# A change to a kernel

A Trainium2 kernel in raw Bass. Each change is traced through the code before it is run; then its result is given, and at the end why.

## The inputs

From the reference program:

~~~python
kernel_name = 'mk_xattn_ffn_d1_seqx_r2_4e2d91'
~~~

The reference program's inputs, by name, type and shape:

~~~text
x: float32 [8, 512, 2048]
ctx_4096: float32 [8, 512, 2048]
L0_xattn_Wt: float32 [512, 512]
L0_xattn_Wp: float32 [512, 512]
L0_xattn_Wg: float32 [512, 512]
L0_xattn_Wz: float32 [512, 64]
L0_xattn_gn_w: float32 [512]
L0_xattn_gn_b: float32 [512]
L0_ffn_up: float32 [16, 128, 512]
L0_ffn_down: float32 [16, 512, 128]
L0_ffn_perm: int32 [2048]
~~~

## The kernel

This version passes the check below. Parts that the changes do not touch are left out, as marked.

~~~python
from collections import Counter, defaultdict
from contextlib import ExitStack
import concourse.bass as bass
from concourse import mybir
F32 = mybir.dt.float32
F32R = mybir.dt.float32r
I32 = mybir.dt.int32
U32 = mybir.dt.uint32
ALU = mybir.AluOpType
ACT = mybir.ActivationFunctionType
AXIS = mybir.AxisListType
B = 8
C = 512
D = 2048
P = 128
NT = C // P
W = 512
NQ = D // W
ND = D // P
NM = 4
# ... lines 21 to 33 stand in the diff
S_LOAD = (-13, -10, -7, -2.8, -1, 3.2, 4.8, 6.8)
YHEADS = {1: (8, 9), 2: (4, 5, 6, 7)}
S_FIRST = ((-5.9, -4.9, -3.9, -2.9), (-9.9, -7.9, -5.9, -3.9))
S_LATE = {4: 2.55, 5: 2.8, 6: 3.3, 7: 4.4}
def units(i):
# ... lines 39 to 42 left out
    half = [8 * (i % 2) + h for h in range(8)]
    if i == 2:
        half = half[6:] + half[:6]
    ws = [(h, [i - 2, i - 1]) for h in half]
    if i == B - 1:
        rest = [8 * ((i + 1) % 2) + h for h in range(8)]
# ... lines 49 to 55 stand in the diff
        self.at = {}
    def up(self, signal, *key, sem=None, by=1):
        sem = sem or signal
        assert (signal, *key) not in self.at, (signal, key)
        self.n[sem] += by
        self.at[(signal, *key)] = (sem, self.n[sem])
        return (sem, self.n[sem])
    def dma(self, signal, *key, sem=None, count=1):
        return self.up(signal, *key, sem=sem, by=16 * count)
def plan():
    n = Counts()
    at, order, free, slot = n.at, [], {}, {}
# ... lines 68 to 70 left out
    def put(t, stage, *a):
        tasks.append((t, len(tasks), stage, a))
    def take(*buffers):
        return [t for k in buffers for t in held.pop(k, [])]
    def give(token, *buffers):
        for k in buffers:
            held[k].append(token)
    def ring(what, size):
        k = nxt[what] % size
        nxt[what] += 1
        return k
# ... lines 82 to 91 left out
    def load_s(i, j):
# ... lines 93 to 96 left out
        n.dma("s", i, j, sem=f"raw{k}", count=2)
# ... lines 98 to 115 left out
    def load_x(i, ct):
        free["x", i, ct] = take(("X", ct))
        n.dma("x", i, ct, sem=f"xin{ct}")
# ... lines 119 to 143 left out
    def y_lo(i, q):
# ... lines 145 to 166 left out
    def spread_sum(i):
        free["sb", i] = take(("FB", SBT))
        n.dma("sb", i, sem="sbt")
# ... lines 170 to 209 left out
    def load_wpl(i):
        u = parts(i)[1]
        free["wpll", i] = take(("R", u, 0), ("R", u, 1))
        n.dma("wpll", i)
        order.append(("load_wpl", i))
# ... lines 215 to 222 stand in the diff
            n.dma("wg", i, sem="wgl")
        order.append(("load_wg", i))
    def keep_wg():
        n.dma("wgk", count=2)
        order.append(("keep_wg",))
    def v_mm(i, ot):
        free["v", i, ot] = take(("PP", ot // 2, ot % 2))
        t = n.up("vmm", i, ot)
        if ot == blocks(i) - 1:
            u = parts(i)[1]
            give(t, ("HX",), ("R", 0, 0), ("R", 0, 1))
            give(t, *([("R", u, 0), ("R", u, 1)] if i else [("G", 0), ("G", 1)]))
        order.append(("v_mm", i, ot))
    def v_att(i, ot):
        if ot == 0:
            free["att", i] = take(("att",))
# ... lines 239 to 245 stand in the diff
        n.dma("ab", r, count=2)
        order.append(("load_ab", r))
    def ab_hi(r):
        free["abh", r] = take(("HX",))
# ... lines 250 to 257 left out
    def m_mm(r, e):
        free["mm", r, e] = take(*banks(2), *banks(3))
        t = n.up("mmm", r, e)
        if e:
            give(t, ("HX",), ("G", 0), ("G", 1))
        order.append(("m_mm", r, e))
    def m_ev(r, e, pr):
        free["mst", r, e, pr] = take(*[("FB", k) for k in STAGE[e, pr]])
# ... lines 266 to 310 stand in the diff
    def g_bank(i):
        return (3, 1) if i == 0 else (1, 1)
    def g_mean_mm(i):
        free["gm", i] = take(("PP", *g_bank(i)))
        give(n.up("gmm", i, 0), ("att",), *([("half",)] if i >= LOCAL else []))
# ... lines 316 to 320 left out
    def g_var_mm(i):
        n.up("gmm", i, 1)
        order.append(("g_var_mm", i))
    def g_var_a(i):
# ... lines 325 to 327 left out
    def g_root(i):
# ... lines 329 to 331 left out
    def g_var_b(i):
# ... lines 333 to 337 left out
    def mean_x1(i):
# ... lines 339 to 387 left out
    def xln2(i, ct, half=None):
# ... lines 389 to 412 left out
    def load_raw(h):
        sem = f"rh{h}" if h in YHEADS[1] + YHEADS[2] else f"rw{h % 2}"
# ... lines 415 to 444 left out
    def g_lo(f, b):
# ... lines 446 to 479 left out
    def scatter(f, b, h):
        k = slot["fb", f]
        give(n.dma("sc", f, sem=f"sc{k}"), ("FB", k))
# ... lines 483 to 499 left out
    def load_wp():
        k = slot["wp"] = ring("raw", NRAW)
        free["wp"] = take(("raw", k))
        n.dma("wp", sem=f"raw{k}")
# ... lines 504 to 514 left out
        for pr in range(2):
# ... lines 516 to 533 left out
    for pr in range(2):
        put(10.5 + 0.1 * pr, fold_hi, pr)
        put(10.7 + 0.1 * pr, fold_lo, pr)
    for k, h in enumerate((10, 11, 12, 13, 14, 15, 0, 1, 2, 3)):
        t = 17 + 1.8 * k
        put(t, load_raw, h)
# ... lines 540 to 546 stand in the diff
    kept = []
    for i in range(B):
        s0 = base[i]
        nb = blocks(i)
        local = i >= LOCAL
        y0, v0, f0 = s0 + 16, s0 + 32, s0 + 32 + nb
        first = i == 0
# ... lines 554 to 569 left out
        for q in range(NQ):
            for ct in range(NT):
                t = s0 + 6 + 2.1 * ct + 0.4 * q + (1.9 if ct == 3 else 0)
                t = 10.4 + 1.4 * ct + 0.22 * q if first else s0 + 11 + 2.1 * ct + 0.5 * q if i == 1 else t
                put(t, bn_x, i, ct, q)
        if first:
            for ct in range(NT):
                put(5.4 + 1.7 * ct, load_x, i, ct)
        put(y0 + 2.2 + late, aggr_x, i)
# ... lines 579 to 588 stand in the diff
                put(y0 - 1.5 + 2.4 * q + 0.5 * ct + 2 * late, add_c, i, q, ct)
        put(y0 + 5.8 + late, sum_c, i)
        put(y0 + 5.9 + late, store_sum, i)
        put(y0 + (7.1 if local else 7.6 + late), spread_sum, i)
        for c1 in range(NT):
# ... lines 594 to 617 stand in the diff
            for e in range(2):
                put(s0 + 8.4 + 1.2 * e, m_mm, r, e)
                for pr in range(2):
                    t = s0 + 8.8 + 1.2 * (e + pr * e) + 0.05 * pr
# ... lines 622 to 631 left out
        if i:
            put(s0 + 12.5 if i > LOCAL else y0 + 1, load_wph, i)
            put(y0 + 12.1, load_wpl, i)
        for ot in range(nb):
# ... lines 636 to 657 stand in the diff
        put(e + 0.9, shift_x1, i)
        put(e + 1.8, turn_sd, i)
        put(e + 1.9, store_sd, i)
        put(f0 + 43 if last else f0 + 29.5 if i == 0 else e + 5, spread_sd, i)
        for ct in range(NT):
            for half in range(2 if last else 0):
# ... lines 664 to 676 left out
        for g, (b, h, x) in enumerate(gs):
            lead = f0 + 2 * g
            tg = max(lead - 6.5, v0 - 1)
            if i == 1 and g < 3:
                tg = v0 - 3.6 + 0.1 * g
            elif g == 0:
                tg = y0 + 7.9 if i == 2 else v0 - 3
            elif 1 < i < B - 1 and g == 1:
# ... lines 685 to 691 stand in the diff
                left = 2 * end - kk
                tu = f0 + (kk - 1 if kk else -1)
                td = f0 + kk + 1.5
                if left < 3:
                    td = f0 + 2 * end + (-0.5 * left if last else (1.5, 0)[left - 1])
# ... lines 697 to 716 left out
    for t, _, stage, a in sorted(tasks, key=lambda t: t[:2]):
# ... lines 718 to 721 left out
class Passed:
    def __init__(self, engine, sems):
        self.engine, self.sems, self.seen = engine, sems, {}
    def wait_ge(self, sem, value):
        if self.seen.get(sem, 0) < value:
            self.seen[sem] = value
            self.engine.wait_ge(self.sems[sem], value)
# ... lines 729 to 731 left out
def build_in(nc, ctx, x, cx, xT, cT, Wt, WpT, Wg, WpS, WgS, WzT, gnw, gnb, up, down, perm, outs):
    def sb(name, shape, dt=F32):
        return ctx.enter_context(nc.sbuf_tensor(name, shape, dt))
    def f32(ap):
        return ap.bitcast(F32)
    order, at, free, slot, total = plan()
    S = {name: ctx.enter_context(nc.semaphore("s_" + name)) for name in total}
    PP = [ctx.enter_context(nc.psum_tensor(f"PP{k}", [P, 2, 512], F32)) for k in range(4)]
# ... lines 740 to 742 left out
    HX = sb("HX", [P, 4, 512], F32R)
    RAW = [sb(f"RAW{k}", [P, 4, 512]) for k in range(NRAW)]
# ... lines 745 to 748 left out
    FB = sb("FB", [P, NFB, 512])
    SMM = sb("SMM", [P, 4, 512])
    SM = [SMM[:, 2 * k:2 * k + 2, :].rearrange("p a n -> p (a n)").rearrange("p (r k c) -> p k r c", r=4, k=2)
# ... lines 752 to 760 stand in the diff
    gb = sb("gb", [P, NT])
    half = sb("half", [P, 2, NT])
# ... lines 763 to 770 left out
    rs = sb("rs", [P, 3, NT])
# ... lines 772 to 781 left out
    gm = sb("gm", [P, 2, NT])
    sm = sb("sm", [P, 6, NT])
# ... lines 784 to 790 stand in the diff
    vq_d = nc.dram_tensor("vq_scratch", [B, 4, 2, P], F32, kind="Internal")
    def cols(k):
# ... lines 793 to 798 left out
    def s_bank(c1):
        return PP[c1 // 2][:, c1 % 2, :]
# ... lines 801 to 805 left out
    def h_tile(f, p, lo):
        name, *k = slot["h", f, p]
        if name == "HX":
            return HX[:, 2 * lo:2 * lo + 2, :]
        return R[k[0]][:, 4 * k[1] + 2 * lo:4 * k[1] + 2 * lo + 2, :]
    def rows_of(f):
        return FB[:, slot["fb", f], :]
    def w_tile(w):
        return R[2][:, 4 * (w - 2):4 * (w - 2) + 4, :] if w in (2, 3) else WW[w % 2]
# ... lines 815 to 823 stand in the diff
        name, k = slot["tb", i, q][0]
        t = FB[:, 0:4, :] if name == "FB" else SMM[:] if name == "SM" else RAW[k][:]
# ... lines 826 to 832 left out
    def tensor(eng):
        pe = Passed(eng, S)
        for stage, *a in order:
# ... lines 836 to 904 left out
            elif stage == "g_mean_mm":
                i = a[0]
                for t in free["gm", i]:
                    pe.wait_ge(*t)
                pe.wait_ge(*at["avg", 3])
                pe.wait_ge(*at["mvy", i, NT])
# ... lines 911 to 919 stand in the diff
                pe.wait_ge(*at["gst", i, "sum"])
                eng.matmul(g_bank(i)[:, 8:12], avg[:], sm[:, 2, :], start=True, stop=True).then_inc(S["gmm"], 1)
# ... lines 922 to 927 left out
                g, wt, pp = G[f % 2], w_tile(w), PP[slot["up", f, p]]
# ... lines 929 to 952 left out
    def scalar(eng):
        act = Passed(eng, S)
        for stage, *a in order:
            if stage == "fold_hi":
                pr = a[0]
                act.wait_ge(*at["wc", pr])
                eng.copy(WC[:, 0, 2 * pr:2 * pr + 2, :], PP[2 + pr][:]).then_inc(S["wch"], 1)
            elif stage == "ab_hi":
                r = a[0]
                act.wait_ge(*at["ab", r])
                for t in free["abh", r]:
                    act.wait_ge(*t)
                eng.copy(HX[:], FB[:, 2:6, :]).then_inc(S["abh"], 1)
            elif stage == "m_ev":
# ... lines 967 to 971 left out
                eng.copy(FB[:, k:k + 2, :], PP[2 + pr][:]).then_inc(S["mev"], 1)
            elif stage == "wp_hi":
                act.wait_ge(*at["wp",])
                eng.copy(HX[:], RAW[slot["wp"]][:]).then_inc(S["wph"], 1)
# ... lines 976 to 981 left out
            elif stage == "y_hi":
# ... lines 983 to 986 left out
                eng.copy(R[slot["y", i, q]][:, 0:4, :], RAW[slot["c", i, q]][:]).then_inc(S["yhi"], 1)
            elif stage == "row_c":
# ... lines 989 to 995 left out
                eng.activation(FB[:, CJ, :], RAW[slot["c", i, q]][:, ct, :], ACT.Identity, scale=1.0,
                               accum_out=sxc[:, ct, q:q + 1]).then_inc(S["cs"], 1)
            elif stage == "y_ev":
# ... lines 999 to 1002 left out
                eng.copy(Z[:, 2 * pr:2 * pr + 2, cols(q)], PP[2 + pr][:]).then_inc(S["yev"], 1)
            elif stage == "s_evh":
                i, c1 = a
                act.wait_ge(*at["sfix", i, c1])
                act.wait_ge(*at["rs1", i])
                if c1 == 0:
                    for t in free["sev", i]:
# ... lines 1010 to 1030 stand in the diff
                cs = slice(hf * 1024, (hf + 1) * 1024)
                act.wait_ge(*at["nm1", i, 1])
                act.wait_ge(*at["x1", i, ct, hf])
# ... lines 1034 to 1042 left out
                eng.activation(junk, Z[:, ct, cs], ACT.Square, bias=nm1[:, 1, ct:ct + 1], scale=1.0,
                               accum_out=sq[:, ct, hf:hf + 1]).then_inc(S["sq"], 1)
            elif stage == "xln2":
                i, ct, half = a
# ... lines 1047 to 1050 left out
                eng.activation(Z[:, ct, cs], Z[:, ct, cs], ACT.Identity, bias=nm2[:, ct:ct + 1],
                               scale=rs[:, 1, ct:ct + 1]).then_inc(S["xln2"], 1)
# ... lines 1053 to 1066 left out
    def vector(eng):
        dve = Passed(eng, S)
        for stage, *a in order:
            if stage == "constants":
                eng.memset(half[:, 0, :], -0.5).then_inc(S["half"], 1)
                eng.memset(half[:, 1, :], 0.5).then_inc(S["half"], 1)
# ... lines 1073 to 1076 left out
                eng.memset(every[:], 1.0 / 64).then_inc(S["avg"], 1)
# ... lines 1078 to 1080 left out
            elif stage == "ab_lo":
# ... lines 1082 to 1085 left out
                eng.tensor_tensor(HX[64:128, 0:2, :], FB[64:128, 2:4, :], f32(HX[64:128, 0:2, :]),
                                  ALU.subtract).then_inc(S["abl"], 1)
                eng.tensor_tensor(GG[:, 2:4, :], FB[:, 4:6, :], f32(HX[:, 2:4, :]),
                                  ALU.subtract).then_inc(S["abl"], 1)
# ... lines 1090 to 1110 stand in the diff
                dve.wait_ge(*at["wch", pr])
                eng.tensor_tensor(WC[:, 1, 2 * pr:2 * pr + 2, :], PP[2 + pr][:],
                                  f32(WC[:, 0, 2 * pr:2 * pr + 2, :]), ALU.subtract).then_inc(S["wcl"], 1)
# ... lines 1114 to 1117 left out
            elif stage == "aggr_x":
# ... lines 1119 to 1127 left out
                eng.tensor_scalar(nmu[:], mv1[:, :, 0], -1.0, None, ALU.mult).then_inc(S["nmu"], 1)
# ... lines 1129 to 1139 left out
            elif stage == "add_c" and a[0] == 0:
# ... lines 1141 to 1143 left out
                eng.tensor_tensor(X[:, ct, cols(q)], X[:, ct, cols(q)], RAW[slot["c", i, q]][:, ct, :],
                                  ALU.add).then_inc(S["xc"], 1)
            elif stage == "sum_c":
# ... lines 1147 to 1154 left out
                eng.tensor_reduce(colc[:, 0:NT], sxc[:], AXIS.X, ALU.add).then_inc(S["sst"], 1)
# ... lines 1156 to 1159 left out
                eng.scalar_tensor_tensor(out=scol[:], in0=mv1[:, :, 0], scalar=float(D), in1=colc[:, 0:NT],
                                         op0=ALU.mult, op1=ALU.add).then_inc(S["sst"], 1)
            elif stage == "s_fix":
# ... lines 1163 to 1166 left out
                bank = s_bank(c1)
                eng.scalar_tensor_tensor(out=bank, in0=FB[:, SBT, :],
                                         scalar=nmu[:, c1:c1 + 1], in1=bank, op0=ALU.mult,
                                         op1=ALU.add).then_inc(S["sfix"], 1)
# ... lines 1171 to 1178 stand in the diff
            elif stage == "bn_y":
                i, q, ot = a
                dve.wait_ge(*at["yev", i, q, ot // 2])
# ... lines 1182 to 1193 left out
            elif stage == "v_att":
                i, ot = a
                dve.wait_ge(*at["vmm", i, ot])
                dve.wait_ge(*at["wg", i])
# ... lines 1198 to 1201 left out
                eng.tensor_tensor_reduce(out=bank, in0=bank, in1=wg_tile(i, ot), scale=1.0,
                                         scalar=0.0, op0=ALU.mult, op1=ALU.add,
                                         accum_out=am[:, 0, ot:ot + 1]).then_inc(S["att"], 1)
            elif stage == "g_mean":
                i = a[0]
                gst = S["gst"]
                dve.wait_ge(*at["gmm", i, 0])
# ... lines 1209 to 1216 stand in the diff
                dve.wait_ge(*at["gst", i, "square"])
                eng.tensor_tensor(sm[:, 2, :], sm[:, 1, :], mvy[:, :, 1], ALU.add).then_inc(gst, 1)
                if i >= LOCAL:
                    dve.wait_ge(*at["gst", i, "high"])
                eng.tensor_scalar(sm[:, 3, :], gm[:, 0, :], 64.0, None, ALU.mult).then_inc(gst, 1)
            elif stage == "g_var_a":
                i = a[0]
                gst = S["gst"]
                dve.wait_ge(*at["gmm", i, 1])
                dve.wait_ge(*at["gst", i, "att"])
                eng.tensor_tensor(sm[:, 4, :], g_bank(i)[:, 8:12], sm[:, 3, :], ALU.mult).then_inc(gst, 1)
                dve.wait_ge(*at["gst", i, "va"])
                eng.tensor_tensor(sm[:, 4, :], sm[:, 4, :], sm[:, 3, :], ALU.mult).then_inc(gst, 1)
            elif stage == "g_var_b":
                i = a[0]
                gst = S["gst"]
                dve.wait_ge(*at["gpw", i, 1])
                eng.tensor_tensor(sm[:, 0, :], rs[:, 2, :], sm[:, 3, :], ALU.mult).then_inc(gst, 1)
                dve.wait_ge(*at["gst", i, "r"])
# ... lines 1236 to 1238 left out
                eng.tensor_tensor(sm[:, 5, :], sm[:, 0, :], gw[:], ALU.mult).then_inc(gst, 1)
                dve.wait_ge(*at["gst", i, "A"])
                eng.tensor_tensor(sm[:, 1, :], gm[:, 1, :], sm[:, 5, :], ALU.mult).then_inc(gst, 1)
                dve.wait_ge(*at["gst", i, "mA"])
# ... lines 1243 to 1245 left out
                eng.tensor_tensor(bc[:], gb[:], sm[:, 1, :], ALU.subtract).then_inc(gst, 1)
            elif stage == "mean_x1":
                i = a[0]
                dve.wait_ge(*at["gst", i, "A"])
                for t in free["nm1", i]:
                    dve.wait_ge(*t)
                eng.tensor_tensor(nm1[:, 0, :], sm[:, 5, :], mvy[:, :, 0], ALU.mult).then_inc(S["nm1"], 1)
                dve.wait_ge(*at["nm1", i, 0])
                eng.scalar_tensor_tensor(out=nm1[:, 1, :], in0=scol[:], scalar=-1.0 / D, in1=nm1[:, 0, :],
                                         op0=ALU.mult, op1=ALU.subtract).then_inc(S["nm1"], 1)
            elif stage == "x1_piece":
                i, ct, hf = a
                cs = slice(hf * 1024, (hf + 1) * 1024)
                dve.wait_ge(*at["gst", i, "A"])
                dve.wait_ge(*at["yev", i, NQ - 1, ct // 2])
                dve.wait_ge(*at["xc", i, NQ - 1, ct])
                eng.scalar_tensor_tensor(out=Z[:, ct, cs], in0=Z[:, ct, cs], scalar=sm[:, 5, ct:ct + 1],
                                         in1=X[:, ct, cs], op0=ALU.mult, op1=ALU.add).then_inc(S["x1"], 1)
            elif stage == "sum_sq":
# ... lines 1265 to 1268 left out
                eng.tensor_reduce(vr[:], sq[:], AXIS.X, ALU.add).then_inc(S["vr"], 1)
            elif stage == "shift_x1":
# ... lines 1271 to 1275 left out
                eng.tensor_tensor(nm2[:], nm1[:, 1, :], rs[:, 1, :], ALU.mult).then_inc(S["nm2"], 1)
# ... lines 1277 to 1279 left out
                dve.wait_ge(*at["gst", i, "bc"])
# ... lines 1281 to 1304 left out
                eng.tensor_tensor(h_tile(f, p, 1), PP[slot["up", f, p]][:], f32(h_tile(f, p, 0)),
                                  ALU.subtract).then_inc(S["hlo"], 1)
            elif stage == "add_r":
# ... lines 1308 to 1310 left out
                eng.tensor_tensor(rows_of(f), PP[1][:, f % 2, :], rows_of(f),
                                  ALU.add).then_inc(S["rr"], 1)
    def gpsimd(eng):
        pool = Passed(eng, S)
        for stage, *a in order:
            if stage == "wp_lo":
                pool.wait_ge(*at["wph",])
                eng.tensor_tensor(GG[:], RAW[slot["wp"]][:], f32(HX[:]), ALU.subtract).then_inc(S["wpl"], 1)
# ... lines 1319 to 1343 left out
            elif stage == "root_x":
                i = a[0]
                pool.wait_ge(*at["mv1", i, NT - 1])
                eng.tensor_scalar(ve[:, 0, :], mv1[:, :, 1], EPS, None, ALU.add).then_inc(S["ve1"], 1)
                pool.wait_ge(*at["ve1", i])
                pool.wait_ge(*at["half", 1])
                for t in free["rs1", i]:
                    pool.wait_ge(*t)
                eng.tensor_tensor(rs[:, 0, :], ve[:, 0, :], half[:, 0, :], ALU.pow).then_inc(S["rs1"], 1)
            elif stage == "root_x1":
                i = a[0]
                pool.wait_ge(*at["vr", i])
                eng.tensor_scalar(ve[:, 1, :], vr[:], 1.0 / D, EPS, ALU.mult, ALU.add).then_inc(S["rs2"], 1)
# ... lines 1357 to 1359 left out
                eng.tensor_tensor(rs[:, 1, :], ve[:, 1, :], half[:, 0, :], ALU.pow).then_inc(S["rs2"], 1)
# ... lines 1361 to 1363 left out
                eng.tensor_tensor(sd[:, 0, :], ve[:, 1, :], half[:, 1, :], ALU.pow).then_inc(S["rs2"], 1)
            elif stage == "g_root":
                i = a[0]
                pool.wait_ge(*at["gst", i, "vaa"])
                eng.tensor_scalar(ve[:, 2, :], sm[:, 4, :], EPS, None, ALU.add).then_inc(S["gpw"], 1)
                pool.wait_ge(*at["gpw", i, 0])
                eng.tensor_tensor(rs[:, 2, :], ve[:, 2, :], half[:, 0, :], ALU.pow).then_inc(S["gpw"], 1)
# ... lines 1371 to 1379 left out
            elif stage == "add_c" and a[0]:
                i, q, ct = a
                pool.wait_ge(*at["c", i, q])
                pool.wait_ge(*at["x", i, ct])
# ... lines 1384 to 1395 stand in the diff
                pool.wait_ge(*at["glo", f])
                pool.wait_ge(*at["sdmb", b])
                rows = rows_of(f).rearrange("p (r c) -> p r c", r=4)
                eng.tensor_tensor(rows, rows, SM[b % 2][:, 0],
                                  ALU.mult).then_inc(S["rmul"], 1)
                pool.wait_ge(*at["rmul", f])
                eng.tensor_tensor(rows, rows, SM[b % 2][:, 1],
                                  ALU.add).then_inc(S["radd"], 1)
# ... lines 1404 to 1408 left out
    def sync(eng):
        sp = Passed(eng, S)
        for stage, *a in order:
            if stage == "load_setup":
                eng.dma_start(Z[:, :, 0:C], Wt.rearrange("(t p) c -> p t c", p=P)).then_inc(S["wt"], 16)
                sp.wait_ge(*at["bd0",])
# ... lines 1415 to 1420 left out
            elif stage == "load_wp":
                for t in free["wp"]:
                    sp.wait_ge(*t)
                eng.dma_start(RAW[slot["wp"]][:], WpT.rearrange("(t p) o -> p t o", p=P)).then_inc(
                    S[f"raw{slot['wp']}"], 16)
            elif stage == "keep_wp":
                sp.wait_ge(*at["wph",])
                sp.wait_ge(*at["wpl",])
                eng.dma_start(wp_d[:, 0:4, :], f32(HX[:])).then_inc(S["wpk"], 16)
                eng.dma_start(wp_d[:, 4:8, :], f32(GG[:])).then_inc(S["wpk"], 16)
            elif stage == "load_s":
                i, j = a
                k = slot["s", i, j]
                for t in free["s", i, j]:
                    sp.wait_ge(*t)
                rows = slice(256 * j, 256 * (j + 1))
                if (i, j) == (0, 0):
                    for t, sem in enumerate((S["sfirst"], S[f"raw{k}"])):
                        for e, src in enumerate((xT, cT)):
                            eng.dma_start(RAW[k][:, 2 * e + t, :],
                                          src[i, rows, :].rearrange("(p t) c -> p t c", t=2)[:, t, :]).then_inc(sem, 16)
                    continue
                eng.dma_start(RAW[k][:, 0:2, :], xT[i, rows, :].rearrange("(p t) c -> p t c", t=2)).then_inc(
                    S[f"raw{k}"], 16)
                eng.dma_start(RAW[k][:, 2:4, :], cT[i, rows, :].rearrange("(p t) c -> p t c", t=2)).then_inc(
                    S[f"raw{k}"], 16)
            elif stage == "load_x":
                i, ct = a
                for t in free["x", i, ct]:
                    sp.wait_ge(*t)
                eng.dma_start(X[:, ct, :], x[i, part(ct), :]).then_inc(S[f"xin{ct}"], 16)
            elif stage == "load_c":
                i, q = a
                k = slot["c", i, q]
                for t in free["c", i, q]:
                    sp.wait_ge(*t)
                eng.dma_start(RAW[k][:], cx[i, :, cols(q)].rearrange("(t p) d -> p t d", p=P)).then_inc(
                    S[f"raw{k}"], 16)
            elif stage == "store_x":
                i, q = a
                sp.wait_ge(*at["tr", i, q, NT - 1])
                for r in range(4):
                    eng.dma_start(xg_rows(i, q, r), tb_part(i, q, r)).then_inc(S[f"xg{q}"], 16)
            elif stage == "load_wg":
# ... lines 1465 to 1471 stand in the diff
                    eng.dma_start(f32(HX[:, :, 256:512]), wg_d[:, :, :]).then_inc(S["wgl"], 16)
                    continue
# ... lines 1474 to 1503 stand in the diff
                sp.wait_ge(*at["wpk",])
                nc1 = blocks(a[0]) * P
                eng.dma_start(f32(HX[:, :, 0:nc1]), wp_d[:, 0:4, 0:nc1]).then_inc(S["wphl"], 16)
            elif stage == "load_wpl":
                for t in free["wpll", a[0]]:
                    sp.wait_ge(*t)
                sp.wait_ge(*at["wpk",])
                nc1 = blocks(a[0]) * P
                eng.dma_start(f32(wpl_unit(a[0])[:, 0:4, 0:nc1]), wp_d[:, 4:8, 0:nc1]).then_inc(S["wpll"], 16)
            elif stage == "load_w":
                w, h, j = a
                for t in free["w", w, j]:
                    sp.wait_ge(*t)
                sp.wait_ge(*at["wk", h])
                eng.dma_start(f32(w_tile(w)[:, 2 * j:2 * j + 2, :]), w_d[h, :, 2 * j:2 * j + 2, :]).then_inc(
                    S[f"w{w if w in (2, 3) else w % 2}{j}"], 16)
            elif stage == "store_sum":
                i = a[0]
                sp.wait_ge(*at["sst", i, "row"])
# ... lines 1523 to 1525 left out
            elif stage == "spread_sum":
                i = a[0]
                sp.wait_ge(*at["vs", i])
                for t in free["sb", i]:
                    sp.wait_ge(*t)
                eng.dma_start(FB[:, SBT, :], vs_d[i].partition_broadcast(P)).then_inc(S["sbt"], 16)
            elif stage == "store_sd":
                i = a[0]
                sp.wait_ge(*at["tsd", i])
# ... lines 1535 to 1537 left out
            elif stage == "spread_sd":
                i = a[0]
                sp.wait_ge(*at["vq", i])
                for t in free["sm", i]:
                    sp.wait_ge(*t)
# ... lines 1543 to 1555 left out
def kernel(x, ctx_4096, L0_xattn_Wt, L0_xattn_Wp, L0_xattn_Wg, L0_xattn_Wz, L0_xattn_gn_w, L0_xattn_gn_b,
# ... lines 1557 to 1563 left out
    ins = {
        "x": x, "cx": ctx_4096, "xT": np.asarray(x).transpose(0, 2, 1), "cT": np.asarray(ctx_4096).transpose(0, 2, 1),
        "Wt": L0_xattn_Wt, "WpT": np.asarray(L0_xattn_Wp).T, "Wg": L0_xattn_Wg,
        "WpS": twice(L0_xattn_Wp), "WgS": twice(L0_xattn_Wg),
        "WzT": np.asarray(L0_xattn_Wz).reshape(8, 64, 64).transpose(0, 2, 1),
# ... lines 1569 to 1575 stand in the diff
        arrays["in_" + name] = a
        args.append(nc.dram_tensor("in_" + name, a.shape, mybir.dt.from_np(a.dtype), kind="ExternalInput").ap())
    args.append([nc.dram_tensor(f"out_{b}", (2048, 512), F32, kind="ExternalOutput").ap() for b in range(8)])
# ... lines 1579 to 1583 left out
~~~

## The check

Each version is built for the chip and then run in the instruction-level simulator with its race detector on. The run must end, and the outputs must be finite and agree with the reference within bounds. A version can fail by a data race, a semaphore race, a deadlock, NaN or inf, wrong values, a read of memory that it has not written, or a refusal by the build. The simulator fills memory that was never written with NaN and refuses most reads of bytes that still belong to an earlier tile.

## Change 1, to the kernel above

~~~diff
--- before.py
+++ after.py
@@ -21,13 +21,11 @@
 EPS = 1e-5
 NRAW = 3
 NFB = 6
-TURN = [(15.9, 19.0, 22.3, 25.5)] + [(13.5, 17.7, 22.8, 30.65)] + [(13.5, 17.7, 22.2, 27.8)] * 5
+TURN = [(15.9, 19.0, 22.3, 25.5)] + [(13.5, 17.7, 22.8, 30.65)] + [(13.5, 17.7, 22.2, 27.8)] + [(13.5, 18.8, 22.6, 27.8)] * 4
 SBT = 5
 CJ = 4
 UPS = (0, 2, 3)
 LOCAL = 3
-GP = (0, 1)
-GD = (2, 3)
 STAGE = {(0, 0): (0, 1), (0, 1): (2, 3), (1, 0): (4, 5), (1, 1): (0, 1)}
 S_EARLY = ([(-1 + 0.2 * dt, 0.5 + 0.2 * dt) for dt in range(4)],
            [(2.0, 2.5), (2.25, 2.75), (3.0, 3.25), (3.5, 3.75)])
@@ -49,7 +47,9 @@
         ws = ws[:1] + [(h, [i - 1]) for h in rest] + ws[1:] + [(h, [i]) for h in range(ND)]
     return ws
 def blocks(i):
-    return NT - 2 if i >= LOCAL else NT
+    return NT - 2 if i > LOCAL else NT - 1 if i == LOCAL else NT
+def sums(i):
+    return range(2 if i == LOCAL else 0, 4)
 class Counts:
     def __init__(self):
         self.n = Counter()
@@ -215,8 +215,8 @@
     def load_wg(i):
         if i == 0:
             n.dma("wg", 0, sem="wg0")
-        elif i < LOCAL:
-            k = slot["wg", i] = slot["c", i, 3]
+        elif i <= LOCAL:
+            k = slot["wg", i] = slot["c", i, 3] if i < LOCAL else ring("raw", NRAW)
             free["wg", i] = take(("raw", k))
             n.dma("wg", i, sem=f"raw{k}")
         else:
@@ -239,7 +239,7 @@
         t = n.up("att", i, ot)
         give(t, ("PP", ot // 2, ot % 2))
         if ot == blocks(i) - 1:
-            give(t, *([("HX",)] if i >= LOCAL else [("raw", slot["wg", i])] if i else [("SM", 0), ("SM", 1)]))
+            give(t, *([("HX",)] if i > LOCAL else [("raw", slot["wg", i])] if i else [("SM", 0), ("SM", 1)]))
         order.append(("v_att", i, ot))
     def load_ab(r):
         free["ab", r] = take(*[("FB", k) for k in range(2, 6)])
@@ -266,45 +266,27 @@
         give(n.up("mev", r, e, pr), *banks(2 + pr))
         order.append(("m_ev", r, e, pr))
     def store_m(r, e, pr):
-        give(n.dma("mst", 2 * r + e, pr, sem=f"mst{e}{pr}"), *[("FB", k) for k in STAGE[e, pr]])
+        give(n.dma("mst", 2 * (1 - r) + e, pr, sem=f"mst{e}{pr}"), *[("FB", k) for k in STAGE[e, pr]])
         order.append(("store_m", r, e, pr))
-    def load_m(i, g):
-        k = slot["m", i, g] = ring("raw", NRAW)
-        free["m", i, g] = take(("raw", k))
-        n.dma("m", i, g, sem=f"raw{k}")
-        order.append(("load_m", i, g))
+    def m_tile(i, c1):
+        return c1 // 2 if i == LOCAL else c1
+    def load_m(i, j):
+        k = slot["m", i, j] = ring("raw", NRAW)
+        free["m", i, j] = take(("raw", k))
+        n.dma("m", i, j, sem=f"raw{k}")
+        order.append(("load_m", i, j))
     def s_dot(i, c1, g):
-        if (c1, g) == (0, GD[0]):
+        if (c1, g) == (0, sums(i)[0]):
             free["dot", i] = take(("dot",))
         t = n.up("dot", i, c1, g)
-        if g == GD[-1]:
+        if g == sums(i)[-1]:
             give(t, ("PP", c1 // 2, c1 % 2))
-        if c1 == NT - 1:
-            give(t, ("raw", slot["m", i, g]))
+            if c1 == NT - 1 or m_tile(i, c1) != m_tile(i, c1 + 1):
+                give(t, ("raw", slot["m", i, m_tile(i, c1)]))
         order.append(("s_dot", i, c1, g))
-    def sums_free(i):
-        if ("half", i) not in free:
-            free["half", i] = take(("half",))
-    def s_cp(i, c1):
-        if c1 == 0:
-            free["sf", i] = take(("SF",))
-        t = n.up("scp", i, c1)
-        give(t, ("PP", c1 // 2, c1 % 2))
-        if c1 == NT - 1:
-            give(t, ("rs1",))
-        order.append(("s_cp", i, c1))
-    def s_mul(i, g, c1):
-        t = n.up("smul", i, g, c1)
-        if (g, c1) == (GP[-1], NT - 1):
-            give(t, ("SF",))
-        order.append(("s_mul", i, g, c1))
-    def s_acc(i, g):
-        sums_free(i)
-        give(n.up("sacc", i, g), ("raw", slot["m", i, g]))
-        order.append(("s_acc", i, g))
     def dot_sum(i):
-        sums_free(i)
-        for g in GD:
+        free["half", i] = take(("half",))
+        for g in sums(i):
             t = n.up("dsum", i, g)
         give(t, ("dot",), ("rs1",))
         order.append(("dot_sum", i))
@@ -540,7 +522,7 @@
         put(t + 3.3, w_hi, h)
         put(t + 3.4, w_lo, h)
         put(t + 3.5, keep_w, h)
-    base = [0, 36, 88] + [156 + 66 * k for k in range(B - 3)]
+    base = [0, 36, 88, 156] + [223 + 66 * k for k in range(B - 4)]
     f = 0
     w = 0
     w_used = {}
@@ -579,10 +561,10 @@
         put(y0 + (2.3 + late if i else 8), root_x, i)
         for q, t in enumerate((s0 + 9, s0 + 11, s0 + 13, y0 + 1.5 + late)):
             put(t, load_c, i, q)
-        put(s0 + 12.6 if i > LOCAL else y0 + 1.1 if local else y0 + (12.4 if i else 4.2), load_wg, i)
+        put(s0 + 12.6 if i > LOCAL else y0 + (12.4 if 0 < i < 3 else 4.2), load_wg, i)
         for q, t in enumerate((y0 - 3, y0 + 0.4, y0 + 4.3, y0 + 8.3)):
             put(t, y_hi, i, q)
-            put(t + 0.2, y_lo, i, q)
+            put(y0 + 9.15 if i > LOCAL and q == 3 else t + 0.2, y_lo, i, q)
         for q, t in enumerate((y0 - 1, y0 + 1.2, y0 + 2.6, y0 + 4.6)):
             for ct in range(NT):
                 put(t + 0.25 * ct + late, row_c, i, q, ct)
@@ -594,24 +576,16 @@
             put(y0 + 10.0 + 0.55 * c1 if local else y0 + 11.3 + (0.6 if i < 2 else 0) + 0.6 * c1, s_fix, i, c1)
             put(y0 + 10.25 + 0.55 * c1 if local else y0 + 11.5 + (0.6 if i < 2 else 0) + 0.6 * c1, s_evh, i, c1)
             put(y0 + 10.9 + 0.55 * c1 if local else y0 + 12.2 + (0.6 if i < 2 else 0) + 0.6 * c1, s_evl, i, c1)
-            if local:
-                put(y0 + 10.3 + 0.55 * c1, s_cp, i, c1)
-                for g in GD:
-                    put(y0 + (13.0, 14.2, 15.3, 16.6)[c1] + 0.1 * (g - GD[0]), s_dot, i, c1, g)
-                put(y0 + 11.4 + 0.55 * c1, s_mul, i, GP[0], c1)
-                put(f0 + 0.3 + 0.7 * c1, s_mul, i, GP[1], c1)
+            for g in sums(i) if local else ():
+                put(y0 + ((13.0, 14.2, 15.3, 16.6) if i == LOCAL else (12.7, 14.2, 15.7, 17.15))[c1] + 0.1 * g, s_dot, i, c1, g)
         if local:
-            put(y0 + 17.2, dot_sum, i)
-            put(y0 + 14.6, s_acc, i, GP[0])
-            put(f0 + 3.4, s_acc, i, GP[1])
-            put(y0 + 4.4, load_m, i, GD[0])
-            put(y0 + 6.2, load_m, i, GP[0])
-            put(y0 + 9.0, load_m, i, GD[1])
-            put(y0 + 16.7, load_m, i, GP[1])
-        if i == 2:
-            put(s0 + 1, keep_wg)
-        if i in (LOCAL - 1, LOCAL):
-            r = i - (LOCAL - 1)
+            put(y0 + (17.2 if i == LOCAL else 17.7), dot_sum, i)
+            for j, t in enumerate((6.2, 9.0) if i == LOCAL else (4.4, 6.2, 9.0, 13.2)):
+                put(y0 + t, load_m, i, j)
+        if i == LOCAL:
+            put(f0 + 4, keep_wg)
+        if i in (LOCAL, LOCAL + 1):
+            r = i - LOCAL
             put(s0 + 1.2, load_ab, r)
             put(s0 + 4.0, ab_hi, r)
             put(s0 + 4.3, ab_lo, r)
@@ -636,22 +610,23 @@
             put(v0 + ot + (0.5 if i and ot == nb - 1 else 0), v_mm, i, ot)
             put(v0 + ot + ((1.4 if i else 0.5) if ot == nb - 1 else 0.95), v_att, i, ot)
         put(v0 + nb - 0.6, aggr_y, i)
-        gs0 = f0 + (3.9 if local else 0)
+        later = 0 < i < B - 1
+        gs0 = f0 + (3.9 if later else 0)
         put(gs0 + 1.2, g_mean_mm, i)
         put(gs0 + 1.25, g_mean, i)
-        put(gs0 + (2.5 if local else 2.3), g_var_mm, i)
-        put(gs0 + (2.55 if local else 2.35), g_var_a, i)
-        put(gs0 + (2.6 if local else 2.4), g_root, i)
-        put(gs0 + (3.4 if local else 3.9 if first else 5.25), g_var_b, i)
+        put(gs0 + (2.5 if later else 2.3), g_var_mm, i)
+        put(gs0 + (2.55 if later else 2.35), g_var_a, i)
+        put(gs0 + (2.6 if later else 2.4), g_root, i)
+        put(gs0 + (3.9 if first or later else 5.25), g_var_b, i)
         last = i == B - 1
         for k in range(8):
             ct, hf = k // 2, k % 2
-            t = f0 + 5 + 0.8 * k if first else f0 + 7.45 + 2 * k if last else base[i + 1] - 0.3 + 0.95 * k
+            t = f0 + 5 + 0.8 * k if first else f0 + 3.25 + 2 * (k + 2) if last else base[i + 1] - 0.3 + 0.95 * k
             put(t, x1_piece, i, ct, hf)
             put(t + (1.2 if last else 0.9), square_x1, i, ct, hf)
             if hf and not last:
                 put(t + 0.1, load_x, i + 1, ct)
-        put(gs0 + (3.45 if local else 4.1 if first else 5.26), mean_x1, i)
+        put(gs0 + (4.1 if first or later else 5.26), mean_x1, i)
         e = f0 + 12 if first else f0 + 22.8 if last else base[i + 1] + 8.6
         put(e, sum_sq, i)
         put(e + 0.1, root_x1, i)
@@ -685,7 +660,7 @@
                 tg = y0 + 13.3 if i == 2 else v0 - 2.2
             put(tg, gather, f, b, h, (g + (4 if i > 1 else 0)) % NFB)
             put(lead - (2.45 if g else 3.9 if i == 2 else 3.0), g_hi, f, b)
-            put(lead - (2.1 if g else 3.7 if i == 2 else 2.8), g_lo, f, b)
+            put(lead - (2.1 if g else 3.7 if i == 2 else 1.7 if i > LOCAL else 2.8), g_lo, f, b)
             put(lead - 2.05, resid, f, b)
             for p in range(2):
                 kk = 2 * g + p
@@ -752,9 +727,8 @@
           for k in range(2)]
     avg = sb("avg", [P, P])
     every = sb("every", [P, P])
-    SF = sb("SF", [P, NT, C])
-    dot = sb("dot", [P, len(GD), NT])
-    dotj = sb("dotj", [P, len(GD), NT])
+    dot = sb("dot", [P, 4, NT])
+    dotj = sb("dotj", [P, 4, NT])
     ag = sb("ag", [P, 4])
     perm_sb = sb("perm_sb", [P, ND], I32)
     gw = sb("gw", [P, NT])
@@ -784,7 +758,7 @@
     bc = sb("bc", [P, NT])
     xg_d = [nc.dram_tensor(f"xg_scratch{b}", [D, C], F32, kind="Internal") for b in range(B)]
     w_d = nc.dram_tensor("w_scratch", [ND, P, 4, 512], F32, kind="Internal")
-    m_d = nc.dram_tensor("m_scratch", [4, P, NT, C], F32, kind="Internal")
+    m_d = nc.dram_tensor("m_scratch", [NT, P, 4, C], F32, kind="Internal")
     wg_d = nc.dram_tensor("wg_scratch", [P, 4, 256], F32, kind="Internal")
     wp_d = nc.dram_tensor("wp_scratch", [P, 8, 512], F32, kind="Internal")
     vs_d = nc.dram_tensor("vs_scratch", [B, C], F32, kind="Internal")
@@ -815,9 +789,13 @@
     def wpl_unit(i):
         return R[2 if i % 2 else 1] if i else GG
     def wg_tile(i, ot):
-        if i >= LOCAL:
+        if i > LOCAL:
             return f32(HX[:, 2 * ot:2 * ot + 2, 256:512])
         return (RAW[slot["wg", i]] if i else SMM)[:, ot, :].rearrange("p (s o) -> p s o", s=2)
+    def m_part(i, c1, g):
+        if i == LOCAL:
+            return RAW[slot["m", i, c1 // 2]][:, 2 * (c1 % 2) + g - 2, :]
+        return RAW[slot["m", i, c1]][:, g, :]
     def g_bank(i):
         return PP[3][:, 1, :] if i == 0 else PP[1][:, 1, :]
     def tb_tile(i, q):
@@ -911,9 +889,9 @@
                 pe.wait_ge(*at["att", i, blocks(i) - 1])
                 t = eng.matmul(g_bank(i)[:, 0:8], avg[:], am[:].rearrange("p a b -> p (a b)"), start=True, stop=True)
                 if i >= LOCAL:
-                    pe.wait_ge(*at["dsum", i, GD[-1]])
-                    pe.wait_ge(*at["sacc", i, GP[-1]])
-                    t = eng.matmul(g_bank(i)[:, 12:16], every[:], ag[:], start=True, stop=True)
+                    pe.wait_ge(*at["dsum", i, sums(i)[-1]])
+                    g0 = sums(i)[0]
+                    t = eng.matmul(g_bank(i)[:, 12 + g0:16], every[:], ag[:, g0:4], start=True, stop=True)
                 t.then_inc(S["gmm"], 1)
             elif stage == "g_var_mm":
                 i = a[0]
@@ -1010,21 +988,6 @@
                         act.wait_ge(*t)
                 eng.activation(R[0][:, c1, :], s_bank(c1), ACT.Identity,
                                scale=rs[:, 0, c1:c1 + 1]).then_inc(S["sevh"], 1)
-            elif stage == "s_cp":
-                i, c1 = a
-                act.wait_ge(*at["sfix", i, c1])
-                act.wait_ge(*at["rs1", i])
-                if c1 == 0:
-                    for t in free["sf", i]:
-                        act.wait_ge(*t)
-                eng.activation(SF[:, c1, :], s_bank(c1), ACT.Identity, scale=rs[:, 0, c1:c1 + 1]).then_inc(S["scp"], 1)
-            elif stage == "s_acc":
-                i, g = a
-                act.wait_ge(*at["smul", i, g, NT - 1])
-                for t in free["half", i]:
-                    act.wait_ge(*t)
-                m = RAW[slot["m", i, g]][:].rearrange("p a n -> p (a n)")
-                eng.activation(m, m, ACT.Identity, scale=1.0, accum_out=ag[:, g:g + 1]).then_inc(S["sacc"], 1)
             elif stage == "square_x1":
                 i, ct, hf = a
                 k = 2 * ct + hf
@@ -1090,21 +1053,21 @@
             elif stage == "s_dot":
                 i, c1, g = a
                 dve.wait_ge(*at["sfix", i, c1])
-                dve.wait_ge(*at["m", i, g])
-                if (c1, g) == (0, GD[0]):
+                dve.wait_ge(*at["m", i, c1 // 2 if i == LOCAL else c1])
+                if (c1, g) == (0, sums(i)[0]):
                     for t in free["dot", i]:
                         dve.wait_ge(*t)
-                m, k = RAW[slot["m", i, g]][:, c1, :], g - GD[0]
+                m = m_part(i, c1, g)
                 eng.tensor_tensor_reduce(out=m, in0=s_bank(c1), in1=m, scale=1.0, scalar=0.0, op0=ALU.mult,
-                                         op1=ALU.add, accum_out=dot[:, k, c1:c1 + 1]).then_inc(S["dot"], 1)
+                                         op1=ALU.add, accum_out=dot[:, g, c1:c1 + 1]).then_inc(S["dot"], 1)
             elif stage == "dot_sum":
                 i = a[0]
-                dve.wait_ge(*at["dot", i, NT - 1, GD[-1]])
+                dve.wait_ge(*at["dot", i, NT - 1, sums(i)[-1]])
                 dve.wait_ge(*at["rs1", i])
                 for t in free["half", i]:
                     dve.wait_ge(*t)
-                for k, g in enumerate(GD):
-                    eng.tensor_tensor_reduce(out=dotj[:, k, :], in0=dot[:, k, :], in1=rs[:, 0, :], scale=1.0, scalar=0.0,
+                for g in sums(i):
+                    eng.tensor_tensor_reduce(out=dotj[:, g, :], in0=dot[:, g, :], in1=rs[:, 0, :], scale=1.0, scalar=0.0,
                                              op0=ALU.mult, op1=ALU.add, accum_out=ag[:, g:g + 1]).then_inc(S["dsum"], 1)
             elif stage == "fold_lo":
                 pr = a[0]
@@ -1171,8 +1134,6 @@
             elif stage == "s_evl":
                 i, c1 = a
                 dve.wait_ge(*at["sevh", i, c1])
-                if i >= LOCAL:
-                    dve.wait_ge(*at["scp", i, c1])
                 eng.scalar_tensor_tensor(out=R[0][:, 4 + c1, :], in0=s_bank(c1), scalar=rs[:, 0, c1:c1 + 1],
                                          in1=f32(R[0][:, c1, :]), op0=ALU.mult,
                                          op1=ALU.subtract).then_inc(S["sevl"], 1)
@@ -1209,8 +1170,9 @@
                 eng.tensor_copy(gm[:].rearrange("p a b -> p (a b)"), g_bank(i)[:, 0:8]).then_inc(gst, 1)
                 dve.wait_ge(*at["gst", i, "gm"])
                 if i >= LOCAL:
-                    eng.tensor_copy(gm[0:64, 0, 2:4], g_bank(i)[0:64, 12:16:2]).then_inc(gst, 1)
-                    eng.tensor_copy(gm[64:128, 0, 2:4], g_bank(i)[64:128, 13:16:2]).then_inc(gst, 1)
+                    g0 = sums(i)[0]
+                    eng.tensor_copy(gm[0:64, 0, 2 + g0 // 2:4], g_bank(i)[0:64, 12 + g0:16:2]).then_inc(gst, 1)
+                    eng.tensor_copy(gm[64:128, 0, 2 + g0 // 2:4], g_bank(i)[64:128, 13 + g0:16:2]).then_inc(gst, 1)
                 eng.tensor_tensor(sm[:, 0, :], am[:, 1, :], gm[:, 1, :], ALU.subtract).then_inc(gst, 1)
                 dve.wait_ge(*at["gst", i, "diff"])
                 eng.tensor_tensor(sm[:, 1, :], sm[:, 0, :], sm[:, 0, :], ALU.mult).then_inc(gst, 1)
@@ -1384,12 +1346,6 @@
                 pool.wait_ge(*at["bn1", i, ct, NQ - 1])
                 eng.tensor_tensor(X[:, ct, cols(q)], X[:, ct, cols(q)], RAW[slot["c", i, q]][:, ct, :],
                                   ALU.add).then_inc(S["xc"], 1)
-            elif stage == "s_mul":
-                i, g, c1 = a
-                pool.wait_ge(*at["m", i, g])
-                pool.wait_ge(*at["scp", i, c1])
-                m = RAW[slot["m", i, g]][:, c1, :]
-                eng.tensor_tensor(m, m, SF[:, c1, :], ALU.mult).then_inc(S["smul"], 1)
             elif stage == "resid":
                 f, b = a
                 pool.wait_ge(*at["ghi", f])
@@ -1465,7 +1421,7 @@
                 if a[0] == 0:
                     eng.dma_start(SMM[:], Wg.rearrange("(t p) o -> p t o", p=P)).then_inc(S["wg0"], 16)
                     continue
-                if a[0] >= LOCAL:
+                if a[0] > LOCAL:
                     sp.wait_ge(*at["wgk",])
                     for t in free["wphl", a[0]]:
                         sp.wait_ge(*t)
@@ -1474,30 +1430,38 @@
                 k = slot["wg", a[0]]
                 for t in free["wg", a[0]]:
                     sp.wait_ge(*t)
-                eng.dma_start(RAW[k][:], Wg.rearrange("(t p) o -> p t o", p=P)).then_inc(S[f"raw{k}"], 16)
+                nb = blocks(a[0])
+                eng.dma_start(RAW[k][:, 0:nb, :], Wg[0:nb * P, :].rearrange("(t p) o -> p t o", p=P)).then_inc(
+                    S[f"raw{k}"], 16)
             elif stage == "keep_wg":
                 for t in range(2):
                     eng.dma_start(wg_d[:, 2 * t:2 * t + 2, :],
                                   Wg[t * P:(t + 1) * P, :].rearrange("p (s o) -> p s o", s=2)).then_inc(S["wgk"], 16)
             elif stage == "load_ab":
                 r = a[0]
+                g = 2 * (1 - r)
                 for t in free["ab", r]:
                     sp.wait_ge(*t)
-                eng.dma_start(FB[:, 2:4, :], WpS[:, 2 * r:2 * r + 2, :]).then_inc(S["ab"], 16)
-                eng.dma_start(FB[:, 4:6, :], WgS[:, 2 * r:2 * r + 2, :]).then_inc(S["ab"], 16)
+                eng.dma_start(FB[:, 2:4, :], WpS[:, g:g + 2, :]).then_inc(S["ab"], 16)
+                eng.dma_start(FB[:, 4:6, :], WgS[:, g:g + 2, :]).then_inc(S["ab"], 16)
             elif stage == "store_m":
                 r, e, pr = a
                 sp.wait_ge(*at["mev", r, e, pr])
                 k = STAGE[e, pr][0]
-                eng.dma_start(m_d[2 * r + e, :, 2 * pr:2 * pr + 2, :], FB[:, k:k + 2, :]).then_inc(S[f"mst{e}{pr}"], 16)
+                eng.dma_start(m_d[2 * pr:2 * pr + 2, :, 2 * (1 - r) + e, :].rearrange("t p c -> p t c"),
+                              FB[:, k:k + 2, :]).then_inc(S[f"mst{e}{pr}"], 16)
             elif stage == "load_m":
-                i, g = a
-                k = slot["m", i, g]
-                for t in free["m", i, g]:
+                i, j = a
+                k = slot["m", i, j]
+                for t in free["m", i, j]:
                     sp.wait_ge(*t)
-                for pr in range(2):
-                    sp.wait_ge(*at["mst", g, pr])
-                eng.dma_start(RAW[k][:], m_d[g]).then_inc(S[f"raw{k}"], 16)
+                for g in sums(i):
+                    sp.wait_ge(*at["mst", g, j if i == LOCAL else j // 2])
+                if i == LOCAL:
+                    eng.dma_start(RAW[k][:].rearrange("p (t g) c -> p t g c", t=2),
+                                  m_d[2 * j:2 * j + 2, :, 2:4, :].rearrange("t p g c -> p t g c")).then_inc(S[f"raw{k}"], 16)
+                else:
+                    eng.dma_start(RAW[k][:], m_d[j]).then_inc(S[f"raw{k}"], 16)
             elif stage == "load_wph":
                 for t in free["wphl", a[0]]:
                     sp.wait_ge(*t)
@@ -1569,7 +1533,7 @@
         "gnw": np.asarray(L0_xattn_gn_w).reshape(4, 128).T, "gnb": np.asarray(L0_xattn_gn_b).reshape(4, 128).T,
         "up": L0_ffn_up, "down": L0_ffn_down, "perm": np.asarray(L0_ffn_perm).reshape(16, 128).T,
     }
-    nc = bacc.Bacc("TRN2", target_bir_lowering=False, num_devices=1, dynamic_dma_scratch_size=8192)
+    nc = bacc.Bacc("TRN2", target_bir_lowering=False, num_devices=1)
     arrays, args = {}, []
     for name, a in ins.items():
         a = np.ascontiguousarray(a)
~~~

### Trace

**Step 1. The hunks, in order.**
- `TURN`: entries 3 to 6 become (13.5, 18.8, 22.6, 27.8). `GP` and `GD` go.
- `blocks(3)` becomes 3; `sums(3)` = 2, 3; `sums(i>3)` = 0..3.
- `load_wg`: i=3 takes a RAW slot from the ring. `v_att` gives that slot back.
- `store_m`, `load_m`, `s_dot`, `dot_sum`: m is keyed by tile. `s_cp`, `s_mul`, `s_acc` and `SF` go.
- `base`: 156, then 223 + 66k.
- Schedule: `load_wg`, `y_lo` (q=3 for i>3 at `y0 + 9.15`), `s_dot`, `load_m`, `keep_wg`, the folds (now i=3, 4), the group statistics, `x1_piece`, `g_lo`.
- Buffers: `dot` and `dotj` [P,4,4]; `m_d` [NT,P,4,C].
- `m_part`, `g_mean_mm`, `s_dot`, `dot_sum`, `s_evl`, `g_mean`, the DMA stages.
- `Bacc` loses `dynamic_dma_scratch_size=8192`.

**Step 2. Do the m layouts agree between store and load?** `store_m` writes `m_d[2 * pr:2 * pr + 2, :, 2 * (1 - r) + e, :]` from a [128,2,512] piece of FB. Round r=0 loads `WpS[:, 2:4]` and `WgS[:, 2:4]`, so it makes g=2 and 3; r=1 makes 0 and 1. For i=3, `load_m` fills RAW as p (t g) c from tiles 2j and 2j+1, g=2:4. `m_part(3, 3, 3)` reads RAW of tile 1 at index 2·1+3−2 = 3, which is t=1, g=3. For i=4, `m_d[j]` is [128,4,512] and `m_part(4, c1, g)` reads index g of tile c1. The indices agree.

**Step 3. Are the stores awaited under the right keys?** `n.dma("mst", 2 * (1 - r) + e, pr, sem=f"mst{e}{pr}")` gives (2, pr) the value 16 on mst0pr and (0, pr) the value 32. Batch 3 waits for g=2, 3 with pr=j; batch 4 waits for all four with `j // 2`. Tile 3 is in pr=1. Both waits cover the tiles loaded.

**Step 4. Do the group statistics read written columns?** For i=3, g0=2: the matmul writes `g_bank(i)[:, 14:16]` from `ag[:, 2:4]`, and `dot_sum` writes both of those columns. The lower copy reads column 14, the upper column 15, each into `gm[.., 0, 3:4]`: one column against one. For i=4, columns 12, 14 and 13, 15 go to 2:4. The new `dot` index g has four planes. Each of these matmuls has `start=True`, and none accumulates on another, so the clearing of has_written bits (the Trainium skill's PSUM page clears bits, not data) does no harm. `am[:, 0, 3]` at i=3 is a finite leftover from batch 2, and its mean in `gm` column 3 is replaced.

**Step 5. Space.** `SF` was 4·512·4 = 8192 bytes per partition. `dot` and `dotj` grow by 64 bytes together. The Trainium skill's SBUF page gives the descriptor carveout as 16 KiB; if the argument's removal restores that from 8192, the net is +64 bytes. Allocations left out keep the total from being formed. The growth is small.

**Step 6. Removed stages.** `s_evl` loses its wait on `scp`, whose stage is gone; `g_mean_mm` loses its wait on `sacc`. `dot_sum` now takes `half` itself and waits for it. `s_dot` reads the bank after `sfix` only, on the same engine as `s_evl`, while `s_evh` reads it on ACT. The order before the first `s_dot` comes from `s_evl` waiting on `sevh`: for c1=0, `s_evl` stands at y0+10.9 and `s_dot` at y0+12.7, both on Vector. For c1=3, `s_evl` is at 12.55 and `s_dot` at 17.15. The bank collision is excluded by that queue order and wait.

**Step 7. RAW ring in batch 3.** c3 is taken at y0+1.5+`late`, wg at y0+4.2, m0 at 6.2, m1 at 9.0. With NRAW=3, m1 takes the slot of c3. `y_lo` for q=3 is at 8.3+0.2 = 8.5, before 9.0. m1 can therefore collect that reader's token.

**Step 8. RAW ring in batch 4.** The four tiles are loaded at `(4.4, 6.2, 9.0, 13.2)` after y0. Let c0, c1, c2, c3 have slots k, k+1, k+2, k. Then m0 has k+1, m1 has k+2, m2 has k. m3 returns to k+1, which `s_dot(4, 0, 3)` gives at 12.7+0.3 = 13.0, before 13.2.

Could an unseen ring user between them shift m2 elsewhere? At y0+9.0, m0 and m1 are held until their dots at 13.0 and 14.5, and c3 is still needed by `y_lo` at 9.15. Three live tiles fill three slots, so the only one left for m2 is that of c3.

**Step 9. Is c3 finished at y0+9.0?** `y_hi` copies `RAW[slot["c", i, q]][:]` into the high part of R at 8.3. The low part is the remainder of the same fp32 tile, so `y_lo` must read it too; its body is left out, but the high copy cannot supply the remainder. The new line is `put(y0 + 9.15 if i > LOCAL and q == 3 else t + 0.2, y_lo, i, q)`. The plan runs `for t, _, stage, a in sorted(tasks, key=lambda t: t[:2])`, so `load_m(4, 2)` at 9.0 runs before `y_lo(4, 3)` at 9.15.

`take` is `held.pop(k, [])`: it collects only tokens already given, and neither it nor `ring` checks that the slot is free. So `free["m", 4, 2]` cannot hold the token of `y_lo(4, 3)`, which is created afterwards. The sync side waits for that list and for `mst`, then issues `eng.dma_start(RAW[k][:], m_d[j])`. Nothing earlier on the sync queue can wait for `y_lo(4, 3)`, since the whole order is by plan time.

Does the reader wait for the load instead? It must use the c3 data, so it cannot sensibly wait for the overwrite. The DMA write of m2 and the `y_lo` read of c3 have no order between them. Formerly `y_lo` stood at 8.5 and the third load at 9.0, so the token existed. The same happens in batches 5, 6 and 7.

**Step 10. Remaining places.** The folds move to i=3, 4 and share FB, HX and G with gathers and weights; their competing times are partly left out and stay open. `keep_wg` at f0+4 of batch 3 precedes `load_wg(4)`, which waits for `wgk`. The `Wg[0:nb * P, :]` load fills 3 of 4 RAW rows, and `wg_tile(3, ot)` reads ot 0..2 only.

**Step 11. Weighing.** Layout, keys and group columns hold. The fault met first is in batch 4: tile 2 of m is loaded into the RAW slot of c3 without a wait for its last reader. The race detector should report it whatever the timing; wrong values would only follow from the same overlap. The residual doubt is the unprinted body of `y_lo`.

Verdict before the run: it fails with a data race (chance of passing: 10 in 100).

### Result

The version failed with a data race.

~~~text
RaceCondition: Single-core race (core 0)
WRITE(RAW0) without proper synchronization with prior op READ(RAW0) which is DVE instruction #747, but this WRITE is only synchronized with DVE instructions through #744. The current op is SDMA packets on HWDGE queue of SP (qSPDynamicHW) engines 0,1,2,3,4,5,6,7,8,9,10,11,12,13,14,15 (#316 on engine 0).
Prior Instruction I-13865 : DVE TensorTensor wait:S[s_yhi]>=20 out=[dt.float32r@R2_set+2048:[[4096, 128], [1, 2048]]] in=[dt.float32@RAW0_set:[[2048, 128], [1, 2048]], dt.float32@R2_set:[[4096, 128], [1, 2048]]] op=AluOpType.subtract  update:S[s_ylo]++1
Current Instruction I-976 :  SP DMACopy wait:S[s_mst11]>=32 out=[dt.float32@RAW0_set:[[2048, 128], [1, 2048]]] in=[dt.float32@m_scratch_set+524288:[[2048, 128], [1, 2048]]] queue=qSPDynamicHW mode=Copy oob_is_err=True cce_op=AluOpType.bypass single_packet=False ant_dge_precooked=True  update:S[s_raw0]+=16
~~~

## Trying a fix

Step 9 found it: DVE #747, reading RAW0 and updating `s_ylo`, is `y_lo(4, 3)`; I-976 writes m tile 2 there. The load is synchronized with DVE only through #744. Planning that load after 9.15 lets `take` collect the reader's token and keeps the retimed `y_lo`, in batches 4 to 7.

~~~diff
--- before.py
+++ after.py
@@ -581,5 +581,5 @@
         if local:
             put(y0 + (17.2 if i == LOCAL else 17.7), dot_sum, i)
-            for j, t in enumerate((6.2, 9.0) if i == LOCAL else (4.4, 6.2, 9.0, 13.2)):
+            for j, t in enumerate((6.2, 9.0) if i == LOCAL else (4.4, 6.2, 9.2, 13.2)):
                 put(y0 + t, load_m, i, j)
         if i == LOCAL:
~~~

At 9.2 the third load follows `y_lo` at 9.15 in every batch above `LOCAL`, so the token exists and the sync queue waits for it. The printed ring takers keep their order, and batch 3 keeps 8.5 before 9.0. The new wait points backwards in the plan, so a deadlock is unlikely. No space changes. The doubt is a later fault hidden by this one, such as `g_lo` now planned after `resid` for the first group. Chance of passing: 77 in 100.

The patched version passed the check.

The pass confirms that planning the third load behind the reader closes the race, in batches 4 to 7 alike; the patched version was not run on a chip. It is a cure: the load now waits for its slot's last reader. It gives up the load's earlier place in the plan. The lines in which `y_lo` gives its token are left out, so that part of the try rests on the pass. Returning `y_lo` to 8.5 would order the pair too, but would undo that line of the change. No run tested that.

## Why change 1 failed

The deciding rule comes from the code: `take` pops only tokens already given, so a load collects a reader's token only if that reader comes earlier in plan order, and here no other wait of the load reaches the reader. Before the change, 8.5 before 9.0 kept that order. The Trainium skill's overview calls unsynchronised access to the same memory a real hazard, so a chip could subtract from the bytes of the m tile; that is not run.

The trace in hindsight. Step 9 decided it, and step 8 supplied the slot. Step 8's argument from live tiles does not hold: `ring` advances a counter and does not look for a free slot; the count of the printed ring calls points to the slot of c3, and the message settles it, since both accesses name `RAW0`. Step 9's reason that nothing earlier on the sync queue can wait for `y_lo(4, 3)`, "since the whole order is by plan time", does not hold either: a wait through `at` may name a stage planned later, as `resid` does with `glo`. That no such wait helps here is shown by the message, in which the write is synchronized only through #744. Step 9 inferred from a left-out body that `y_lo` "must read it too", and the message's TensorTensor subtract confirms it. The patched version's pass leaves standing, as far as the check goes, steps 2 to 7 and the folds left open in step 10. The failing run named batch 4 alone; for batches 5, 6 and 7 the claim follows from the same printed line. The doubt in the try's forecast, a `g_lo` planned after `resid`, brought no second fault.

To carry over. When a stage's time is moved in a planner whose `take` collects only tokens already given, compare the new time with every later reuse of the ring slot that the stage reads. A reader planned after the load that reuses its slot gives that load no token to wait for, and the two race unless another wait orders them.
